# A change to a kernel

A Trainium2 kernel in raw Bass. Each change is traced through the code before it is run; then its result is given, and at the end why.

## The inputs

From the reference program:

~~~python
kernel_name = 'mk_gnn_ffn_d1_gnn_r32_80f084'
~~~

The reference program's inputs, by name, type and shape:

~~~text
x: float32 [3125, 256]
src: int32 [53125]
dst: int32 [53125]
edge_attr_16: float32 [53125, 16]
L0_gnn_ee_w1: float32 [5, 16, 256]
L0_gnn_ee_b1: float32 [5, 256]
L0_gnn_ee_w2: float32 [5, 256, 256]
L0_gnn_ee_b2: float32 [5, 256]
L0_gnn_eps: float32 [5]
L0_gnn_mlp_w1: float32 [5, 256, 512]
L0_gnn_mlp_b1: float32 [5, 512]
L0_gnn_bn1_g: float32 [5, 512]
L0_gnn_bn1_b: float32 [5, 512]
L0_gnn_mlp_w2: float32 [5, 512, 256]
L0_gnn_mlp_b2: float32 [5, 256]
L0_gnn_bn_g: float32 [5, 256]
L0_gnn_bn_b: float32 [5, 256]
L0_ffn_sW1: float32 [256, 256]
L0_ffn_sb1: float32 [256]
L0_ffn_sW2: float32 [256, 128]
L0_ffn_sb2: float32 [128]
L0_ffn_sW3: float32 [128, 256]
L0_ffn_sb3: float32 [256]
L0_ffn_eW1: float32 [4, 256, 128]
L0_ffn_eb1: float32 [4, 128]
L0_ffn_eW2: float32 [4, 128, 64]
L0_ffn_eb2: float32 [4, 64]
L0_ffn_eW3: float32 [4, 64, 256]
L0_ffn_eb3: float32 [4, 256]
L0_ffn_gW: float32 [256, 4]
L0_ffn_gb: float32 [4]
~~~

## The kernel

This version passes the check below. Parts that the changes do not touch are left out, as marked.

~~~python
import concourse.bass as bass
from concourse import mybir
from contextlib import ExitStack
F32 = mybir.dt.float32
F32R = mybir.dt.float32r
I32 = mybir.dt.int32
ALU = mybir.AluOpType
ACT = mybir.ActivationFunctionType
AX = mybir.AxisListType.X
ds = bass.ds
N, D, DE, L, E = 3125, 256, 16, 5, 53125
D2 = 2 * D
TP = 125
NT = N // TP
# ... lines 15 to 19 left out
assert NG % UN == 0 and N == NT * TP and E == EC * TP
# ... lines 21 to 23 left out
BIG = 3.0e38
CH = [(t, min(4, NT - t)) for t in range(0, NT, 4)]
NCH = len(CH)
# ... lines 27 to 32 left out
NBLK = -(-(E + TAIL) // (2 * BLK)) * 2
EP = NBLK * BLK
ATT_B = [(b, min(8, NBLK - b)) for b in range(0, NBLK, 8)]
# ... lines 36 to 38 left out
V_B1, V_G1, V_BB1, V_B2, V_G2, V_BB2, V_EPS, V_FLOOR, NV = 0, 4, 8, 12, 14, 16, 18, 19, 20
NE, EH1, EH2, SH1, SH2 = 4, 128, 64, 256, 128
class Link:
    def __init__(self, eng, sem, base=0):
        self.eng, self.sem, self.base, self.n = eng, sem, base, 0
# ... lines 44 to 47 left out
def gnn_moe_kernel(nc, x, src, dst, edge_attr, ee_w1, ee_b1, ee_w2, ee_b2, eps, mlp_w1, mlp_b1,
# ... lines 49 to 51 left out
    with ctx:
        def sb(name, shape, dt=F32):
            return ctx.enter_context(nc.sbuf_tensor(name, shape, dt))
        def sem(name):
            return ctx.enter_context(nc.semaphore(name))
# ... lines 57 to 59 left out
        table = nc.dram_tensor("node_table", [N, D], F32, kind="Internal").ap()
        h = sb("h", [128, NT, D])
        agg = sb("agg", [128, NT, D])
        u = sb("u", [128, 4, N])
        u_flat = u[:, :, :].rearrange("p f n -> p (f n)")
        agg_flat = agg[:, :, :].rearrange("p t d -> p (t d)")
        z2 = agg_flat[:, 0:2 * N].rearrange("p (f n) -> p f n", f=2)
        node_tab = u_flat[:, 0:NT * D].rearrange("p (t d) -> p t d", d=D)
        yT = u_flat[:, 0:2 * N].rearrange("p (f n) -> p f n", f=2)
        ATT_W = NBLK * Q * DE
        att_all = u_flat[:, 0:ATT_W].rearrange("p (b q w) -> p b q w", q=Q, w=DE)
# ... lines 71 to 76 stand in the diff
        ones = sb("ones", [128, 128])
        part_id = sb("part_id", [128, 1])
        w1_high = sb("w1_high", [128, 1])
        w1_low = sb("w1_low", [128, 1])
        vec_all = sb("vec_all", [128, L, NV])
# ... lines 82 to 101 left out
        def carve(*shape):
# ... lines 103 to 106 left out
            assert carve.at <= NT * D
# ... lines 108 to 116 left out
        w1_raw = sb("w1_raw", [KA, D])
        w1_h = sb("w1_h", [KA, D], F32R)
        w1_l = sb("w1_l", [KA, D], F32R)
        w1_s = sb("w1_s", [KA, D], F32R)
        w2_raw = sb("w2_raw", [128, 2, D])
        w2_h = sb("w2_h", [128, 2, D], F32R)
        w2_l = sb("w2_l", [128, 2, D], F32R)
        b2_all = sb("b2_all", [128, D])
        m1 = sb("m1", [128, 2, D2])
        m2 = sb("m2", [128, 4, D])
# ... lines 127 to 131 left out
        e_sb = sb("e_sb", [128, 4, 2, D])
        msg_h = sb("msg_h", [128, 2, 2, D], F32R)
        msg_l = sb("msg_l", [128, 2, 2, D], F32R)
        pick = sb("pick", [128, 2, 2, TP + 1], F32R)
        zT = sb("zT", [128, 2, 2, 500])
        v = sb("v", [128, 2, 4, 500])
        st1 = sb("st1", [128, 4, NCH, 6])
        st2 = sb("st2", [128, 2, NCH, 6])
        mv = sb("mv", [128, NT, 2])
        st_ln = sb("st_ln", [128, NT, 6])
        r_a, r_b, r_y, r_t, r_s, r_o = (sb(f"r{k}", [128, NT]) for k in range(6))
        sW1_s = sb("sW1_s", [128, 2, SH1])
        sW2_s = sb("sW2_s", [128, 2, SH2])
        sW3_s = sb("sW3_s", [128, D])
        eW1_s = sb("eW1_s", [128, NE, 2, EH1])
        eW2_s = sb("eW2_s", [128, NE, 2 * EH2])
        eW3_s = sb("eW3_s", [128, 2, D])
# ... lines 149 to 154 left out
        b_out = sb("b_out", [1 + NE, D])
        lg = sb("lg", [128, NT, NE])
        pr = sb("pr", [128, NT, NE])
        rk = sb("rk", [128, NE, NT])
        cmp = sb("cmp", [128, NT])
# ... lines 160 to 165 stand in the diff
        ps = ctx.enter_context(nc.psum_tensor("ps", [128, 8, 512], F32))
        edges_in, x_in, vec_in, moe_in = sem("edges_in"), sem("x_in"), sem("vec_in"), sem("moe_in")
# ... lines 168 to 174 left out
        att_here, att_again = sem("att_here"), sem("att_again")
        staged_att = [sem(f"staged_att{b}") for b in range(2)]
        scattered = [sem(f"scattered{b}") for b in range(2)]
        d_pre, d_lay, d_moe = sem("d_pre"), sem("d_lay"), sem("d_moe")
# ... lines 179 to 185 stand in the diff
        m_in = sem("m_in")
        at_in = [sem(f"at_in{b}") for b in range(UN)]
# ... lines 188 to 194 left out
        v_made, z2_mm, z2_ev, bn2_ready = sem("v_made"), sem("z2_mm"), sem("z2_ev"), sem("bn2_ready")
        zn_made, zn_tr = sem("zn_made"), sem("zn_tr")
        xr_in, y_made, y_tr, y_ev0, y_ev1 = sem("xr_in"), sem("y_made"), sem("y_tr"), sem("y_ev0"), sem("y_ev1")
        lg_mm, lg_ev, ex_ask, ex_done, w_made = (sem("lg_mm"), sem("lg_ev"), sem("ex_ask"),
# ... lines 199 to 206 stand in the diff
            link(nc.vector.tensor_tensor(t, y, y, ALU.mult))
            link(nc.vector.tensor_tensor(t, t, a, ALU.mult))
# ... lines 209 to 232 stand in the diff
            eng.wait_ge(flag_made, 1)
            return eng.value_load(unsorted[0:1, 0:1], min_val=0, max_val=E) > 0
        def load_attributes(sp, a, loaded):
            for k, (b0, nb) in enumerate(ATT_B):
                whole = min(b0 + nb, FULL)
                if a is edge_attr:
                    sp.dma_start(att_all[:, b0:whole, :, :].rearrange("p b q w -> p b (q w)"),
                                 a[b0 * BLK:whole * BLK, :].rearrange("(b p q) w -> p b (q w)", p=128, q=Q))\
                        .then_inc(loaded(k), 16)
                else:
                    for b in range(b0, whole):
                        sp.dma_start(att_all[:, b, :, :], a[b * BLK:(b + 1) * BLK, :]
                                     .rearrange("(p q) w -> p q w", q=Q)).then_inc(loaded(k), 16)
                if b0 <= FULL < b0 + nb:
# ... lines 247 to 251 left out
        def loads_of(k):
            b0, nb = ATT_B[k]
            return (1 if b0 < FULL else 0) + (2 if b0 <= FULL < b0 + nb else 0)
        def raw_of(k, half):
            b0, nb = ATT_B[k]
            b0, nb = b0 + half * nb // 2, nb // 2
            return att_all[:, b0:b0 + nb, :, :].rearrange("p b q w -> p (b q) w").unsqueeze(2)\
                .to_broadcast([128, nb * Q, 2, DE])
        def hl_of(k, half):
            return att_hl[:, k % 2, 0:ATT_B[k][1] // 2 * Q, half * 4 * DE:(half + 1) * 4 * DE]\
                .rearrange("p k (a w) -> p k a w", a=2)
        VEC_IN = 16 * (4 * 3 + 2 * 3 + 1)
        def load_edge_weights(sp, l):
# ... lines 265 to 271 left out
            sp.dma_start(b2_all[:, :], ee_b2[ds(l, 1), :].to_broadcast([128, D])).then_inc(w_in, 16)
        W_LOADS = 8
        def edge_weights_high(act, l):
            act.wait_ge(w_in, (l + 1) * 16 * W_LOADS)
            nc.scalar.copy(w1_h[:, :], w1_raw[:, :]).then_inc(w_high, 1)
            nc.scalar.copy(w2_h[:, :, :], w2_raw[:, :, :]).then_inc(w_high, 1)
        def edge_weights_low(link, dve, l):
            vc = nc.vector
            dve.wait_ge(w_high, (l + 1) * 2)
            link(vc.tensor_tensor(w1_l[:, :], w1_raw[:, :], w1_h[:, :].bitcast(F32), ALU.subtract))
            link(vc.tensor_scalar(w1_raw[:, :], w1_h[:, :].bitcast(F32), w1_high[0:KA, :], None, ALU.mult))
            link(vc.scalar_tensor_tensor(out=w1_s[:, :], in0=w1_l[:, :].bitcast(F32), scalar=w1_low[0:KA, :],
                                         in1=w1_raw[:, :], op0=ALU.mult, op1=ALU.add))
            vc.tensor_tensor(w2_l[:, :, :], w2_raw[:, :, :], w2_h[:, :, :].bitcast(F32),
                             ALU.subtract).then_inc(w_ready, 1)
        with nc.Block() as block:
            @block.sync
            def _(sp):
                sp.dma_start(dst_i, dst.rearrange("(p c) -> p c", p=TP)).then_inc(edges_in, 16)
# ... lines 291 to 299 stand in the diff
                    for f in range(k):
                        sp.dma_start(vec_all[:, :, col + f],
                                     a[:, f * 128:(f + 1) * 128].rearrange("l p -> p l")).then_inc(vec_in, 16)
                sp.dma_start(vec_all[:, :, V_EPS], eps.unsqueeze(0).to_broadcast([128, L])).then_inc(vec_in, 16)
                branch = is_unsorted(sp)
                with sp.If(branch):
# ... lines 306 to 319 left out
                    sp.dma_start(ends_d[0:E, :], rec[:, 0:ATT]).then_inc(ends_out, 16)
                    for k in range(len(ATT_B)):
# ... lines 322 to 327 stand in the diff
                moe = [(sW1_s[:, :, :], sW1.rearrange("(k p) f -> p k f", p=128)),
                       (sW2_s[:, :, :], sW2.rearrange("(k p) f -> p k f", p=128)),
# ... lines 330 to 337 left out
                for e in range(NE):
                    half = slice((e % 2) * EH2, (e % 2 + 1) * EH2)
# ... lines 340 to 345 left out
                sp.wait_ge(vec_in, VEC_IN)
                sp.wait_ge(moe_in, 16 * len(moe))
                for b in range(2):
                    sp.wait_ge(att_out[b], 32 * ((len(ATT_B) + 1 - b) // 2))
                sp.wait_ge(ends_out, 32)
            @block.gpsimd
            def _(pool):
                gp = nc.gpsimd
                gp.memset(lower[:, :], 1.0).then_inc(pool_own, 1)
                gp.memset(ones[:, :], 1.0).then_inc(pool_own, 1)
                gp.memset(ident[:, :], 0.0).then_inc(pool_own, 1)
                gp.memset(sel[:, :, :], 0.0).then_inc(pool_own, 1)
                pool.wait_ge(pool_own, 4)
                gp.affine_select(out=ident[:, :], in_=ident[:, :], compare_op=ALU.not_equal, fill=1.0,
                                 base=0, pattern=[[-1, 128]], channel_multiplier=1).then_inc(consts, 1)
                gp.affine_select(out=lower[:, :], in_=lower[:, :], compare_op=ALU.is_gt, fill=0.0,
                                 base=0, pattern=[[1, 128]], channel_multiplier=-1).then_inc(consts, 1)
                gp.affine_select(out=sel[:, :, :].rearrange("p q (r c) -> p q r c", r=2),
                                 in_=sel[:, :, :].rearrange("p q (r c) -> p q r c", r=2),
                                 compare_op=ALU.not_equal, fill=1.0, base=1,
                                 pattern=[[2, 2], [1, 2], [0, EH2]], channel_multiplier=-1).then_inc(consts, 1)
                gp.iota(iota_n[:, :], pattern=[[1, TP]], base=0, channel_multiplier=0,
                        allow_small_or_imprecise_dtypes=True).then_inc(consts, 1)
                gp.iota(part_id[:, :], pattern=[[0, 1]], base=0, channel_multiplier=1,
                        allow_small_or_imprecise_dtypes=True).then_inc(consts, 1)
                gp.iota(g_iota[:, :], pattern=[[1, NG]], base=0, channel_multiplier=0,
                        allow_small_or_imprecise_dtypes=True).then_inc(consts, 1)
                branch = is_unsorted(pool)
                with pool.If(branch):
                    def scatter(k, b, turn):
                        pool.wait_ge(staged, 3 * (k + 1))
                        pool.wait_ge(staged_att[b], 16 * turn)
                        pool.sem_inc(pool_pace)
                        for c in range(SB):
                            gp.indirect_dma_start(
                                rec, bass.IndirectOffsetOnAxis(ap=stage_ix[0:TP, b, c:c + 1], axis=0),
                                stage[0:TP, b, c, :], None).then_inc(scattered[b], 16)
                    with pool.Fori(0, NSB // 2) as i:
# ... lines 384 to 390 stand in the diff
                act.dma_start(ends_d[E:E + TAIL, :].unsqueeze(0), pad).then_inc(ends_out, 16)
                branch = is_unsorted(act)
# ... lines 393 to 407 left out
                    stage_block(NSB - 1, 0)
                with act.Else():
# ... lines 410 to 417 stand in the diff
                    if k >= 2:
                        act.wait_ge(att_tr, k - 1)
                    for half in range(2):
                        nc.scalar.copy(hl_of(k, half)[..., 0:DE].bitcast(F32R), raw_of(k, half)).then_inc(att_high, 1)
                def evacuate(k):
                    b, (b0, nb) = k % 2, ATT_B[k]
# ... lines 424 to 426 left out
                    nc.scalar.copy(att_t[b][:, 0:nb // 2 * BLK].rearrange("p (r c q) -> p r c q", c=128, q=Q),
                                   ps[:, 4 * b:4 * b + nb // 2, :].rearrange("p r (q c) -> p r c q", q=Q))\
                        .then_inc(att_ev, 1)
                    act.wait_ge(att_ev, k + 1)
                    for half in range(2):
                        start, width = (b0 + half * nb // 2) * BLK, nb // 2 * BLK
                        act.dma_start(attr_t[:, start:start + width],
                                      att_t[b][half * 64:(half + 1) * 64, 0:width]).then_inc(att_out[b], 16)
                high_part(0)
                for k in range(len(ATT_B)):
# ... lines 437 to 442 stand in the diff
                link = Link(dve, d_pre)
                vc.memset(eW2_s[:, :, :], 0.0).then_inc(zeros_made, 1)
                vc.memset(att_all[:, FULL:NBLK, :, :], 0.0).then_inc(zeros_made, 1)
                link(vc.memset(pad[:, :, SRC], 0.0))
                vc.memset(pad[:, :, DST], float(2 * N)).then_inc(zeros_made, 1)
# ... lines 448 to 457 left out
                vc.tensor_reduce(breaks[0:TP, 0:1], bucket[:, 0:EC - 1], AX, ALU.add).then_inc(d_pre, 1)
# ... lines 459 to 461 left out
                for b in range(NT):
# ... lines 463 to 465 left out
                    vc.tensor_scalar(m, dst_f, float((b + 1) * TP), 0.0, ALU.is_lt, ALU.add,
                                     accum_out=upto[0:TP, b:b + 1]).then_inc(d_pre, 1)
                dve.wait_ge(d_pre, link.n)
                link(vc.tensor_tensor(breaks[:, 0:1], breaks[:, 0:1], breaks[:, 1:2], ALU.add))
# ... lines 470 to 477 left out
                link(vc.tensor_scalar(cnt_i[:, :], cnt[:, :], float(GS - 1), None, ALU.add))
# ... lines 479 to 482 left out
                link(vc.scalar_tensor_tensor(out=slack[:, :], in0=groups[:, :], scalar=-float(GS), in1=cnt[:, :],
                                             op0=ALU.mult, op1=ALU.add))
                link(vc.tensor_scalar(slack_b[:, :], ones[0:NT, :], slack[:, 0:1], None, ALU.mult))
                dve.wait_ge(groups_summed, 1)
                link(vc.tensor_tensor(groups_end[:, :], groups[:, :], ps[0:NT, 3, 0:1], ALU.add))
# ... lines 488 to 490 left out
                link(vc.scalar_tensor_tensor(out=first_f[:, :], in0=g_iota[0:1, :], scalar=float(GS),
                                             in1=ps[0:1, 4, 0:NG], op0=ALU.mult, op1=ALU.add))
# ... lines 493 to 497 left out
                link(vc.tensor_tensor(w1_high[:, :], w1_high[:, :], w1_low[:, :], ALU.add))
                link(vc.tensor_scalar(w1_low[:, :], w1_high[:, :], -1.0, 1.0, ALU.mult, ALU.add))
                branch = is_unsorted(dve)
                with dve.If(branch):
# ... lines 502 to 505 left out
                    for b in range(1, NT):
                        chain(vc.scalar_tensor_tensor(out=bucket, in0=dst_f, scalar=float(b * TP), in1=bucket,
                                                      op0=ALU.is_ge, op1=ALU.add))
                    chain(vc.memset(offset[:, :], -1.0))
                    chain(vc.tensor_tensor(offset[0:TP, :], offset[0:TP, :], ps[0:TP, 2, 0:NT], ALU.add))
                    chain(vc.tensor_tensor(offset[0:TP, 1:NT], offset[0:TP, 1:NT], ps[0:TP, 6, 0:NT - 1], ALU.add))
                    for b in range(NT):
                        chain(vc.tensor_scalar(mask, bucket, float(b), None, ALU.is_equal))
                        chain(vc.tensor_tensor_scan(prefix, ones_c, mask, 0.0, ALU.mult, ALU.add))
                        chain(vc.tensor_scalar(prefix, prefix, offset[0:TP, b:b + 1], None, ALU.add))
# ... lines 516 to 534 stand in the diff
                pe.wait_ge(consts, 6)
                nc.tensor.matmul(ps[0:NT, 0, 0:1], tile_part[0:TP, :], ones[0:TP, 0:1], start=True, stop=True)
                nc.tensor.matmul(ps[0:1, 1, 0:1], breaks[:, 0:1], ones[:, 0:1], start=True, stop=True)
                nc.tensor.matmul(ps[:, 2, 0:NT], lower[:, :], tile_part[:, :], start=True, stop=True)
                nc.tensor.matmul(ps[:, 6, 0:NT], ones[0:TP, :], upto[0:TP, :], start=True, stop=True)\
                    .then_inc(parts_summed, 1)
                pe.wait_ge(groups_made, 1)
                nc.tensor.matmul(ps[0:NT, 3, 0:1], lower[0:NT, 0:NT], groups[:, :], start=True, stop=True)\
                    .then_inc(groups_summed, 1)
                pe.wait_ge(ended_made, 1)
                nc.tensor.matmul(ps[:, 4, 0:NG], slack_b[:, :], ended[:, :], start=True, stop=True)
                nc.tensor.matmul(ps[:, 5, 0:NG], ones[0:NT, :], ended[:, :], start=True, stop=True)\
                    .then_inc(ended_summed, 1)
                for k, (b0, nb) in enumerate(ATT_B):
                    b = k % 2
                    pe.wait_ge(att_low, 2 * k + 2)
                    if k >= 2:
                        pe.wait_ge(att_ev, k - 1)
                    for r in range(nb // 2):
                        for q in range(Q):
                            last = nc.tensor.transpose(ps[:, 4 * b + r, q * 128:(q + 1) * 128],
                                                       att_hl[:, b, r * Q + q, :], ident[:, :])
                    last.then_inc(att_tr, 1)
# ... lines 558 to 569 left out
        def make_table(engine, t0, nt):
            engine.tensor_tensor(node_tab[0:TP, t0:t0 + nt, :], h[0:TP, t0:t0 + nt, :],
                                 b2_all[0:TP, :].unsqueeze(1).to_broadcast([TP, nt, D]), ALU.add)\
# ... lines 573 to 575 left out
        with nc.Block() as block:
            @block.sync
            def _(sp):
                def load_slots(g, b):
                    first = sp.value_load(first_edge[0:1, ds(g, 1)], min_val=0, max_val=E)
                    sp.dma_start(at[0:4 * DE, b, :].bitcast(F32), attr_t[:, ds(first, GS)]).then_inc(at_in[b], 16)
                    sp.dma_start(meta[:, b, :, :].bitcast(F32), ends_d[ds(first, GS), :]
                                 .rearrange("(j p) w -> p j w", j=2)).then_inc(meta_in[b], 16)
                def store_table(chunks_before):
                    for c, (t0, nt) in enumerate(CH):
                        sp.wait_ge(tab_made, chunks_before + c + 1)
                        sp.dma_start(table.rearrange("(t p) d -> p t d", p=TP)[:, t0:t0 + nt, :],
                                     node_tab[0:TP, t0:t0 + nt, :]).then_inc(tab_out, 16)
                for b in range(UN):
                    load_slots(b, b)
                store_table(0)
                with sp.Fori(0, L) as l:
                    for k in range(2):
                        sp.dma_start(m1[:, k, :], mlp_w1[ds(l, 1), k * 128:(k + 1) * 128, :]
                                     .rearrange("a p f -> (a p) f")).then_inc(m_in, 16)
                    for k in range(4):
                        sp.dma_start(m2[:, k, :], mlp_w2[ds(l, 1), k * 128:(k + 1) * 128, :]
                                     .rearrange("a p f -> (a p) f")).then_inc(m_in, 16)
                    sp.wait_ge(w_ready, l + 1)
                    sp.sem_inc(sp_pace)
                    load_edge_weights(sp, (l + 1) % L)
                    with sp.Fori(1, NIT) as i:
                        for b in range(UN):
                            g = i * UN + b
                            sp.wait_ge(mm1, l * NG + g - (UN - 1))
                            sp.wait_ge(picked, l * NG + g - (UN - 1))
                            sp.wait_ge(msg_high, l * NG + g - (UN - 1))
                            sp.sem_inc(sp_pace)
                            load_slots(g, b)
                    sp.wait_ge(mm1, (l + 1) * NG)
                    sp.wait_ge(picked, (l + 1) * NG)
                    sp.wait_ge(msg_high, (l + 1) * NG)
                    sp.sem_inc(sp_pace)
                    for b in range(UN):
                        load_slots(b, b)
                    store_table((l + 1) * NCH)
            @block.gpsimd
            def _(pool):
                with pool.Fori(0, L) as l:
                    pool.wait_ge(tab_out, (l + 1) * 16 * NCH)
                    pool.sem_inc(pool_pace)
                    def gather(g, i, b):
                        pool.wait_ge(meta_in[b], (l * NIT + i + 1) * 16)
                        pool.wait_ge(e_out, l * NG + g + 1)
                        pool.sem_inc(pool_pace)
                        for j in range(2):
                            nc.gpsimd.indirect_dma_start(
                                e_sb[:, b % 4, j, :], None, table,
                                bass.IndirectOffsetOnAxis(ap=meta[:, b, j, SRC:SRC + 1], axis=0),
                                compute_op=ALU.add).then_inc(gathered[b % 4], 16)
                    with pool.Fori(0, NIT) as i:
                        for b in range(UN):
                            gather(i * UN + b, i, b)
                    for c, (t0, nt) in enumerate(CH):
                        pool.wait_ge(w_in, (l + 2) * 16 * W_LOADS)
                        pool.wait_ge(h_rows, (l + 1) * NT + t0 + nt)
                        make_table(nc.gpsimd, t0, nt)
            def z2_out(act, l, c):
                t0, nt = CH[c]
                n = nt * TP
                for f in range(2):
                    act.wait_ge(z2_mm, l * NCH * 2 + c * 2 + f + 1)
# ... lines 643 to 645 left out
            def _(act):
                with act.Fori(0, L) as l:
# ... lines 648 to 681 left out
                    def z_out(c):
                        n = CH[c][1] * TP
                        act.wait_ge(z_tr, l * NCH + c + 1)
                        if c >= 2:
                            act.wait_ge(u_mm, l * NCH * 4 + (c - 1) * 4)
                        nc.scalar.copy(zT[:, c % 2, 0, 0:n], ps[:, 6, 0:n]).then_inc(z_ev0, 1)
                    z_out(0)
                    for c, (t0, nt) in enumerate(CH):
                        n = nt * TP
                        if c + 1 < NCH:
                            z_out(c + 1)
                        for f in range(4):
                            act.wait_ge(u_mm, l * NCH * 4 + c * 4 + f + 1)
                            nc.scalar.activation(u[:, f, t0 * TP:t0 * TP + n], ps[:, f, 0:n], ACT.Identity,
                                                 bias=vec[:, V_B1 + f:V_B1 + f + 1]).then_inc(u_ev, 1)
                    edge_weights_high(act, l + 1)
                    sqrt_for(act, 128, 4, l * 2 + 2)
                    act.wait_ge(bn1_ready, l + 1)
                    for c, (t0, nt) in enumerate(CH):
                        n = nt * TP
                        if c >= 2:
                            act.wait_ge(z2_mm, l * NCH * 2 + (c - 1) * 2)
                        for f in range(4):
                            nc.scalar.activation(v[:, c % 2, f, 0:n], u[:, f, t0 * TP:t0 * TP + n], ACT.Relu,
                                                 bias=r_o[:, f:f + 1], scale=r_s[:, f:f + 1]).then_inc(v_made, 1)
                        if c >= 1:
                            z2_out(act, l, c - 1)
                    z2_out(act, l, NCH - 1)
                    sqrt_for(act, 128, 2, l * 2 + 3)
                    act.wait_ge(bn2_ready, l + 1)
                    for c, (t0, nt) in enumerate(CH):
                        for f in range(2):
# ... lines 714 to 719 stand in the diff
                link(nc.vector.tensor_tensor(r_t[:, 0:n], mv[:, 0:n, 0], r_s[:, 0:n], ALU.mult))
                nc.vector.tensor_tensor(r_o[:, 0:n], vec[:, v_b:v_b + n], r_t[:, 0:n], ALU.subtract)\
                    .then_inc(ready, 1)
            @block.vector
            def _(dve):
                vc = nc.vector
                for t0, nt in CH:
                    make_table(vc, t0, nt)
                with dve.Fori(0, L) as l:
                    CL = 1 + 14 + 4 + 3
                    link = Link(dve, d_lay, l * CL)
                    link(vc.tensor_copy(vec[:, :], vec_all[:, ds(l, 1), :].rearrange("p a v -> p (a v)")))
# ... lines 732 to 752 left out
                    def add_sums(g, b):
# ... lines 754 to 759 left out
                        dst_tile = agg[0:TP, ds(t, 1), :].rearrange("p a d -> p (a d)")
                        vc.tensor_tensor(dst_tile, dst_tile, ps[0:TP, 4 + b % 2, 0:D], ALU.add).then_inc(added, 1)
                    hidden_low(0, 0)
                    def step(g, i, b):
                        if has(g, 1):
                            hidden_low(g + 1, (b + 1) % 2)
                        if isinstance(g, int) and g < 3:
                            third = slice(g * NT // 3, (g + 1) * NT // 3)
                            vc.tensor_scalar(agg[0:TP, third, :], h[0:TP, third, :], vec[0:TP, V_EPS:V_EPS + 1],
# ... lines 769 to 781 left out
                    def z_out(c):
                        n = CH[c][1] * TP
                        dve.wait_ge(z_tr, l * NCH + c + 1)
                        if c >= 2:
                            dve.wait_ge(u_mm, l * NCH * 4 + (c - 1) * 4)
                        vc.tensor_copy(zT[:, c % 2, 1, 0:n], ps[:, 7, 0:n]).then_inc(z_ev1, 1)
                    z_out(0)
                    for c, (t0, nt) in enumerate(CH):
# ... lines 790 to 792 left out
                        for f in range(4):
                            dve.wait_ge(u_ev, l * NCH * 4 + c * 4 + f + 1)
                            last = vc.bn_stats(st1[:, f, c, :], u[:, f, t0 * TP:t0 * TP + n])
                    link(last)
                    dve.sem_inc(dve_pace)
# ... lines 798 to 802 left out
                    for c, (t0, nt) in enumerate(CH):
                        for f in range(2):
                            dve.wait_ge(z2_ev, l * NCH * 2 + c * 2 + f + 1)
                            last = vc.bn_stats(st2[:, f, c, :], z2[:, f, t0 * TP:(t0 + nt) * TP])
                    link(last)
                    dve.sem_inc(dve_pace)
# ... lines 809 to 812 left out
                    for t in range(NT):
# ... lines 814 to 817 left out
                        last.then_inc(h_rows, 1)
                    dve.wait_ge(h_rows, (l + 2) * NT)
                    assert link.n == CL, link.n
            @block.tensor
            def _(pe):
                with pe.Fori(0, L) as l:
                    pe.wait_ge(w_ready, l + 1)
                    pe.wait_ge(h_rows, (l + 1) * NT)
# ... lines 826 to 847 left out
                    def sums(g, b):
# ... lines 849 to 853 left out
                        for n, (j, m) in enumerate(((0, msg_h), (0, msg_l), (1, msg_h), (1, msg_l))):
                            last = nc.tensor.matmul(ps[0:TP, 4 + s, 0:D], pick[:, s, j, 0:TP], m[:, s, j, :],
# ... lines 856 to 869 left out
                    def z_transposed(c):
                        t0, nt = CH[c]
                        for half in range(2):
                            for t in range(nt):
                                last = nc.tensor.transpose(ps[:, 6 + half, t * TP:(t + 1) * TP],
                                                           agg[0:TP, t0 + t, half * 128:(half + 1) * 128],
# ... lines 876 to 878 left out
                    for c, (t0, nt) in enumerate(CH):
                        n = nt * TP
                        pe.wait_ge(z_ev0, l * NCH + c + 1)
                        pe.wait_ge(z_ev1, l * NCH + c + 1)
                        if c + 1 < NCH:
                            z_transposed(c + 1)
                        for f in range(4):
                            if c >= 1:
                                pe.wait_ge(u_ev, l * NCH * 4 + (c - 1) * 4 + f + 1)
                            for k in range(2):
                                last = nc.tensor.matmul(ps[:, f, 0:n], m1[:, k, f * 128:(f + 1) * 128],
                                                        zT[:, c % 2, k, 0:n], start=(k == 0), stop=(k == 1))
                            last.then_inc(u_mm, 1)
                    for c, (t0, nt) in enumerate(CH):
                        n = nt * TP
                        pe.wait_ge(v_made, l * NCH * 4 + c * 4 + 4)
                        if c >= 2:
                            pe.wait_ge(z2_ev, l * NCH * 2 + (c - 1) * 2)
                        for f in range(2):
# ... lines 898 to 900 left out
                            last.then_inc(z2_mm, 1)
                    for c, (t0, nt) in enumerate(CH):
                        pe.wait_ge(zn_made, l * NCH * 2 + c * 2 + 2)
                        for t in range(t0, t0 + nt):
                            if t >= 4:
                                pe.wait_ge(h_rows, (l + 1) * NT + t - 3)
# ... lines 907 to 910 left out
        with nc.Block() as block:
            @block.sync
            def _(sp):
                for b in range(UN):
                    sp.wait_ge(at_in[b], 16 * (L * NIT + 1))
# ... lines 916 to 922 stand in the diff
                                 agg[0:TP, t0:t0 + nt, :]).then_inc(out_done, 16)
                sp.wait_ge(out_done, 16 * NCH)
            def h1_of(c):
                return zT[:, c % 2, :, :]
            def e1_of(c):
                return v[:, c % 2, :, :]
            h2_all = u_flat[:, 6400:7400].rearrange("p (s n) -> p s n", s=2)
            e2_all = u_flat[:, 7400:9400].rearrange("p (s q n) -> p s q n", s=2, q=2)
            def e2_of(c):
                return e2_all[:, c % 2, :, :]
            def units(c):
                t0, nt = CH[c]
                n = nt * TP
                y = [yT[:, k, t0 * TP:t0 * TP + n] for k in range(2)]
                got = [([(sW1_s[:, k, f * 128:(f + 1) * 128], y[k]) for k in range(2)],
                        sb1_s[:, f:f + 1], h1_of(c)[:, f, 0:n]) for f in range(2)]
                got += [([(eW1_s[:, e, k, :], y[k]) for k in range(2)],
                         eb1_s[:, e:e + 1], e1_of(c)[:, e, 0:n]) for e in range(NE)]
                got += [([(sW2_s[:, k, :], h1_of(c)[:, k, 0:n]) for k in range(2)],
                         sb2_s[:, 0:1], h2_all[:, c % 2, 0:n])]
                got += [([(eW2_s[:, 2 * q + r, :], e1_of(c)[:, 2 * q + r, 0:n]) for r in range(2)],
                         eb2_s[:, q:q + 1], e2_of(c)[:, q, 0:n]) for q in range(2)]
                return got
            @block.vector
# ... lines 947 to 959 stand in the diff
                                     gb_s[0:TP, :].unsqueeze(1).to_broadcast([TP, nt, NE]), ALU.add)\
                        .then_inc(lg_ev, 1)
                dve.wait_ge(lg_ev, NCH)
                mx, sm = r_a[0:TP, 0:NT], r_s[0:TP, 0:NT]
# ... lines 964 to 967 left out
                vc.tensor_tensor(g_, g_, over(mx), ALU.subtract).then_inc(ex_ask, 1)
                dve.wait_ge(ex_done, 1)
                link(vc.tensor_reduce(sm, p_, AX, ALU.add))
# ... lines 971 to 973 left out
                for j in range(NE):
                    for k in range(j + 1, NE):
                        link(vc.tensor_tensor(cmp[0:TP, :], pr[0:TP, :, j], pr[0:TP, :, k], ALU.is_ge))
                        link(vc.tensor_tensor(rk[0:TP, k, :], rk[0:TP, k, :], cmp[0:TP, :], ALU.add))
                        link(vc.tensor_tensor(cmp[0:TP, :], pr[0:TP, :, k], pr[0:TP, :, j], ALU.is_gt))
                        link(vc.tensor_tensor(rk[0:TP, j, :], rk[0:TP, j, :], cmp[0:TP, :], ALU.add))
                link(vc.tensor_reduce(mx, p_, AX, ALU.max))
                vc.tensor_tensor(g_, p_, over(mx), ALU.subtract).then_inc(ex_ask, 1)
# ... lines 982 to 984 left out
                link(vc.tensor_reduce(sm, p_, AX, ALU.add))
                link(vc.reciprocal(sm, sm))
                link(vc.memset(w5[0:TP, :, 0:1], 1.0))
                vc.tensor_tensor(w5[0:TP, :, 1:1 + NE], p_, over(sm), ALU.mult).then_inc(w_made, 1)
                nd = 0
                for c, (t0, nt) in enumerate(CH):
# ... lines 991 to 1000 left out
                    for t in range(t0, t0 + nt):
                        nd += 1
# ... lines 1003 to 1035 stand in the diff
                    for half in range(2):
                        for t in range(nt):
                            last = nc.tensor.transpose(ps[:, 2 * (c % 2) + half, t * TP:(t + 1) * TP],
# ... lines 1039 to 1044 stand in the diff
                        pe.wait_ge(lg_ev, c - 1)
                    for t in range(nt):
                        for k in range(2):
                            last = nc.tensor.matmul(ps[0:TP, 4 + c % 2, t * NE:(t + 1) * NE],
# ... lines 1049 to 1055 stand in the diff
                    if nd >= 4:
                        s, value = readers[nd - 4]
# ... lines 1058 to 1061 left out
                for c, (t0, nt) in enumerate(CH):
                    readers += [(d_ev, 3 * c + k + 1) for k in range(3)]
                    readers += [(out_made, t + 1) for t in range(t0, t0 + nt)]
                for c, (t0, nt) in enumerate(CH):
                    n = nt * TP
                    for k, (terms, _, _) in enumerate(units(c)):
# ... lines 1068 to 1071 left out
                        if na >= 4:
                            pe.wait_ge(a_ev, na - 3)
                        for m, (w, r) in enumerate(terms):
                            last = nc.tensor.matmul(ps[:, na % 4, 0:n], w, r, start=(m == 0),
# ... lines 1076 to 1082 stand in the diff
                                                           w5[0:TP, t0 + t, :], ident[0:TP, 0:TP])
                            last.then_inc(d_mm, 1)
# ... lines 1085 to 1091 left out
                    for t in range(nt):
                        cols = slice(t * TP, (t + 1) * TP)
# ... lines 1094 to 1097 left out
                        for m, (w, r) in enumerate(terms):
                            last = nc.tensor.matmul(ps[0:TP, b, 0:D], w, r, start=(m == 0), stop=(m == 3))
# ... lines 1100 to 1120 left out
~~~

## The check

Each version is built for the chip and then run in the instruction-level simulator with its race detector on. The run must end, and the outputs must be finite and agree with the reference within bounds. A version can fail by a data race, a semaphore race, a deadlock, NaN or inf, wrong values, a read of memory that it has not written, or a refusal by the build. The simulator fills memory that was never written with NaN and refuses most reads of bytes that still belong to an earlier tile.

## Change 1, to the kernel above

~~~diff
--- before.py
+++ after.py
@@ -71,6 +71,8 @@
         scratch = [u_flat[0:TP, ATT_W + k * EC:ATT_W + (k + 1) * EC] for k in range(10)]
         dst_f, bucket, mask, prefix, rank, part, ones_c = scratch[:7]
         src_i, dst_i, place_i = (a.bitcast(I32) for a in scratch[7:])
+        x_rest = u_flat[:, NT * D:]
+        XT = (4 * N - NT * D) // D
         ident = sb("ident", [128, 128])
         iota_n = sb("iota_n", [128, TP])
         lower = sb("lower", [128, 128])
@@ -160,6 +162,9 @@
         w5 = sb("w5", [128, NT, 1 + NE])
         sel = sb("sel", [1 + NE, 2, 128])
         wT = sb("wT", [1 + NE, 2, 500])
+        x_parts = [(x_rest[0:TP, 0:XT * D].rearrange("p (t d) -> p t d", d=D), slice(0, XT)),
+                   (zT[0:TP, :, :, :].rearrange("p s a c -> p (s a c)")[:, 0:(NT - XT) * D]
+                    .rearrange("p (t d) -> p t d", d=D), slice(XT, NT))]
         att_t = [e_sb[:, :, :, :].rearrange("p a b c -> p (a b c)"),
                  v[:, :, :, :].rearrange("p a b c -> p (a b c)")]
         pad = v[0:1, :, :, :].rearrange("p a b c -> p (a b c)")[:, 2048:2048 + 2 * TAIL]            .rearrange("p (n w) -> p n w", w=2)
@@ -179,7 +184,7 @@
         att_loaded = [sem(f"att_loaded{k}") for k in range(len(ATT_B))]
         att_high, att_low, att_tr, att_ev = sem("att_high"), sem("att_low"), sem("att_tr"), sem("att_ev")
         att_out = [sem(f"att_out{b}") for b in range(2)]
-        sqrt_ask, sqrt_done, norm_ready = sem("sqrt_ask"), sem("sqrt_done"), sem("norm_ready")
+        sqrt_ask, sqrt_done = sem("sqrt_ask"), sem("sqrt_done")
         agg_set = sem("agg_set")
         h_rows, tab_made, tab_out = sem("h_rows"), sem("tab_made"), sem("tab_out")
         w_in, w_high, w_ready = sem("w_in"), sem("w_high"), sem("w_ready")
@@ -199,8 +204,8 @@
                                                  sem("ex_done"), sem("w_made"))
         a_mm, a_ev, d_mm, d_ev = sem("a_mm"), sem("a_ev"), sem("d_mm"), sem("d_ev")
         out_made, out_done = sem("out_made"), sem("out_done")
-        def rsqrt(link, dve, var, rows, n, asked):
-            a, b, y, t = (r[0:rows, 0:n] for r in (r_a, r_b, r_y, r_t))
+        def rsqrt(link, dve, var, rows, n, asked, c0=0):
+            a, b, y, t = (r[0:rows, c0:c0 + n] for r in (r_a, r_b, r_y, r_t))
             link(nc.vector.tensor_scalar(a, var, EPS, None, ALU.add))
             nc.vector.reciprocal(b, a).then_inc(sqrt_ask, 1)
             dve.wait_ge(sqrt_done, asked)
@@ -209,24 +214,23 @@
             link(nc.vector.tensor_scalar(t, t, -0.5, 1.5, ALU.mult, ALU.add))
             link(nc.vector.tensor_tensor(y, y, t, ALU.mult))
             return y
-        def sqrt_for(act, rows, n, asked):
+        def sqrt_for(act, rows, n, asked, c0=0):
             act.wait_ge(sqrt_ask, asked)
-            nc.scalar.activation(r_y[0:rows, 0:n], r_b[0:rows, 0:n], ACT.Sqrt).then_inc(sqrt_done, 1)
-        def norm_stats(link, dve, a, asked, ready):
-            for t in range(NT):
+            nc.scalar.activation(r_y[0:rows, c0:c0 + n], r_b[0:rows, c0:c0 + n], ACT.Sqrt).then_inc(sqrt_done, 1)
+        def norm_stats(link, a, t0, nt):
+            for t in range(t0, t0 + nt):
                 nc.vector.bn_stats(st_ln[0:TP, t, :], a[0:TP, t, :]).then_inc(link.sem, 1)
-            link.n += NT
+            link.n += nt
+        def norm_scales(link, dve, t0, nt, asked):
             dve.wait_ge(link.sem, link.base + link.n)
-            for t in range(NT):
+            for t in range(t0, t0 + nt):
                 nc.vector.bn_aggr(mv[0:TP, t, :], st_ln[0:TP, t, :]).then_inc(link.sem, 1)
-            link.n += NT
+            link.n += nt
             dve.wait_ge(link.sem, link.base + link.n)
-            rsqrt(link, dve, mv[0:TP, :, 1], TP, NT, asked)
-            dve.sem_inc(ready)
-        def norm_apply(pool, a, o, nth, ready, made):
-            pool.wait_ge(ready, nth)
-            for t in range(NT):
-                nc.gpsimd.tensor_scalar(o[0:TP, t, :], a[0:TP, t, :], mv[0:TP, t, 0:1], r_y[0:TP, t:t + 1],
+            rsqrt(link, dve, mv[0:TP, t0:t0 + nt, 1], TP, nt, asked, t0)
+        def norm_apply(a, o, t0, nt, made):
+            for t in range(t0, t0 + nt):
+                nc.vector.tensor_scalar(o[0:TP, t, :], a[0:TP, t, :], mv[0:TP, t, 0:1], r_y[0:TP, t:t + 1],
                                         ALU.subtract, ALU.mult).then_inc(made, 1)
         ctx.enter_context(nc.allow_non_contiguous_dma(reason="small vectors and slot records"))
         def is_unsorted(eng):
@@ -291,9 +295,9 @@
                 sp.dma_start(dst_next[0:TP - 1, :], dst[EC:E].rearrange("(p c) -> p c", c=EC)[:, 0:1])\
                     .then_inc(edges_in, 16)
                 sp.dma_start(src_i, src.rearrange("(p c) -> p c", p=TP)).then_inc(edges_in, 16)
-                sp.dma_start(h[0:TP, :, :], x.rearrange("(t p) d -> p t d", p=TP)).then_inc(x_in, 16)
                 sp.wait_ge(zeros_made, 3)
                 load_attributes(sp, edge_attr, lambda k: att_loaded[k])
+                sp.dma_start(h[0:TP, :, :], x.rearrange("(t p) d -> p t d", p=TP)).then_inc(x_in, 16)
                 load_edge_weights(sp, 0)
                 for col, k, a in ((V_B1, 4, mlp_b1), (V_G1, 4, bn1_g), (V_BB1, 4, bn1_b),
                                   (V_B2, 2, mlp_b2), (V_G2, 2, bn_g), (V_BB2, 2, bn_b)):
@@ -322,6 +326,9 @@
                         sp.wait_ge(att_loaded[k], 16 * loads_of(k))
                     load_attributes(sp, rec[:, ATT:RW], lambda k: att_again)
                     sp.wait_ge(att_again, 16 * (FULL + 2))
+                for k in range(len(ATT_B)):
+                    sp.wait_ge(att_loaded[k], 16 * loads_of(k))
+                    sp.sem_inc(att_here)
                 for k in range(len(ATT_B)):
                     sp.wait_ge(att_loaded[k], 16 * loads_of(k))
                     sp.sem_inc(att_here)
@@ -384,7 +391,6 @@
                         scatter(2 * i, 0, i + 1)
                         scatter(2 * i + 1, 1, i + 1)
                     scatter(NSB - 1, 0, NSB // 2 + 1)
-                norm_apply(pool, h, h, 1, norm_ready, h_rows)
             @block.scalar
             def _(act):
                 act.wait_ge(zeros_made, 3)
@@ -410,8 +416,6 @@
                     act.wait_ge(ends_made, 2)
                     act.dma_start(ends_d[0:E, :].rearrange("(p c) w -> p c w", p=TP), ends[0:TP, :, :])\
                         .then_inc(ends_out, 16)
-                edge_weights_high(act, 0)
-                sqrt_for(act, TP, NT, 1)
                 def high_part(k):
                     b0, nb = ATT_B[k]
                     act.wait_ge(att_here, k + 1)
@@ -437,6 +441,9 @@
                     if k + 1 < len(ATT_B):
                         high_part(k + 1)
                     evacuate(k)
+                    if k == NCH:
+                        sqrt_for(act, TP, NT, 1)
+                edge_weights_high(act, 0)
             @block.vector
             def _(dve):
                 vc = nc.vector
@@ -516,19 +523,27 @@
                         chain(vc.tensor_tensor(part, mask, prefix, ALU.mult))
                         chain(vc.tensor_tensor(rank, rank, part, ALU.add))
                     vc.tensor_copy(place_i, rank).then_inc(places_made, 1)
-                dve.wait_ge(vec_in, VEC_IN)
-                link(vc.tensor_scalar(vec_all[:, :, V_EPS], vec_all[:, :, V_EPS], 1.0, None, ALU.add))
-                link(vc.memset(vec_all[:, :, V_FLOOR], 0.0))
-                link(vc.memset(vec_all[:, L - 1:L, V_FLOOR], -BIG))
-                edge_weights_low(link, dve, 0)
-                dve.wait_ge(x_in, 16)
-                norm_stats(link, dve, h, 1, norm_ready)
-                for k, (b0, nb) in enumerate(ATT_B):
+                def low_parts(k):
                     for half in range(2):
                         dve.wait_ge(att_high, 2 * k + half + 1)
                         hl = hl_of(k, half)
                         vc.tensor_tensor(hl[..., DE:2 * DE], raw_of(k, half), hl[..., 0:DE], ALU.subtract)\
                             .then_inc(att_low, 1)
+                for k in range(len(ATT_B)):
+                    low_parts(k)
+                    if k == 1:
+                        dve.wait_ge(x_in, 16)
+                    if 1 <= k <= NCH:
+                        norm_stats(link, h, *CH[k - 1])
+                    if k == NCH:
+                        norm_scales(link, dve, 0, NT, 1)
+                for c in CH:
+                    norm_apply(h, h, *c, h_rows)
+                edge_weights_low(link, dve, 0)
+                dve.wait_ge(vec_in, VEC_IN)
+                link(vc.tensor_scalar(vec_all[:, :, V_EPS], vec_all[:, :, V_EPS], 1.0, None, ALU.add))
+                link(vc.memset(vec_all[:, :, V_FLOOR], 0.0))
+                link(vc.memset(vec_all[:, L - 1:L, V_FLOOR], -BIG))
             @block.tensor
             def _(pe):
                 pe.wait_ge(parts_made, 2)
@@ -714,6 +729,10 @@
                             a = z2[:, f, t0 * TP:(t0 + nt) * TP]
                             nc.scalar.activation(a, a, ACT.Identity, bias=r_o[:, f:f + 1],
                                                  scale=r_s[:, f:f + 1]).then_inc(zn_made, 1)
+                act.wait_ge(v_made, L * NCH * 4)
+                act.wait_ge(z2_mm, L * NCH * 2)
+                for rows, tiles in x_parts:
+                    act.dma_start(rows, x.rearrange("(t p) d -> p t d", p=TP)[:, tiles, :]).then_inc(xr_in, 16)
             def bn_affine(link, dve, n, v_g, v_b, asked, ready):
                 y = rsqrt(link, dve, mv[:, 0:n, 1], 128, n, asked)
                 link(nc.vector.tensor_tensor(r_s[:, 0:n], y, vec[:, v_g:v_g + n], ALU.mult))
@@ -916,7 +935,6 @@
                     sp.wait_ge(meta_in[b], 16 * (L * NIT + 1))
                 sp.wait_ge(w_in, 16 * W_LOADS * (L + 1))
                 sp.wait_ge(tab_out, 16 * NCH * (L + 1))
-                sp.dma_start(node_tab[0:TP, :, :], x.rearrange("(t p) d -> p t d", p=TP)).then_inc(xr_in, 16)
                 for c, (t0, nt) in enumerate(CH):
                     sp.wait_ge(out_made, t0 + nt)
                     sp.dma_start(out.rearrange("(t p) d -> p t d", p=TP)[:, t0:t0 + nt, :],
@@ -947,13 +965,26 @@
             def _(dve):
                 vc = nc.vector
                 link = Link(dve, d_moe)
-                dve.wait_ge(xr_in, 16)
-                link(vc.tensor_tensor(h[0:TP, :, :], h[0:TP, :, :], node_tab[0:TP, :, :], ALU.add))
-                norm_stats(link, dve, h, 2 * L + 2, norm_ready)
+                dve.wait_ge(xr_in, 32)
+                dve.wait_ge(tab_out, 16 * NCH * (L + 1))
+                for rows, tiles in x_parts:
+                    link(vc.tensor_tensor(h[0:TP, tiles, :], h[0:TP, tiles, :], rows, ALU.add))
+                for c in CH:
+                    norm_stats(link, h, *c)
+                norm_scales(link, dve, 0, NT, 2 * L + 2)
+                def y_out(c):
+                    t0, nt = CH[c]
+                    dve.wait_ge(y_tr, c + 1)
+                    vc.tensor_copy(yT[:, 1, t0 * TP:(t0 + nt) * TP], ps[:, 2 * (c % 2) + 1, 0:nt * TP])\
+                        .then_inc(y_ev1, 1)
+                norm_apply(h, agg, *CH[0], y_made)
+                norm_apply(h, agg, *CH[1], y_made)
+                y_out(0)
                 for c, (t0, nt) in enumerate(CH):
-                    n = nt * TP
-                    dve.wait_ge(y_tr, c + 1)
-                    vc.tensor_copy(yT[:, 1, t0 * TP:t0 * TP + n], ps[:, 2 * (c % 2) + 1, 0:n]).then_inc(y_ev1, 1)
+                    if c + 2 < NCH:
+                        norm_apply(h, agg, *CH[c + 2], y_made)
+                    if c + 1 < NCH:
+                        y_out(c + 1)
                     dve.wait_ge(lg_mm, c + 1)
                     vc.tensor_tensor(lg[0:TP, t0:t0 + nt, :],
                                      ps[0:TP, 4 + c % 2, 0:nt * NE].rearrange("p (t e) -> p t e", e=NE),
@@ -1003,33 +1034,34 @@
                         dve.wait_ge(d_mm, nd)
                         vc.tensor_tensor(agg[0:TP, t, :], ps[0:TP, 4 + (nd - 1) % 4, 0:D], h[0:TP, t, :],
                                          ALU.add).then_inc(out_made, 1)
-            @block.gpsimd
-            def _(pool):
-                norm_apply(pool, h, agg, 2, norm_ready, y_made)
             @block.scalar
             def _(act):
                 sqrt_for(act, TP, NT, 2 * L + 2)
+                act.wait_ge(tab_out, 16 * NCH * (L + 1))
                 for c, (t0, nt) in enumerate(CH):
                     n = nt * TP
                     act.wait_ge(y_tr, c + 1)
                     nc.scalar.copy(yT[:, 0, t0 * TP:t0 * TP + n], ps[:, 2 * (c % 2), 0:n]).then_inc(y_ev0, 1)
-                for k in range(2):
-                    act.wait_ge(ex_ask, k + 1)
+                def exp_for(k):
+                    act.wait_ge(ex_ask, k)
                     nc.scalar.activation(pr[0:TP, :, :], lg[0:TP, :, :], ACT.Exp).then_inc(ex_done, 1)
+                exp_for(1)
                 na = 0
                 for c, (t0, nt) in enumerate(CH):
                     if c >= 2:
                         act.wait_ge(out_made, CH[c - 1][0])
                     for _, bias, where in units(c):
+                        if na == 4:
+                            exp_for(2)
                         na += 1
                         act.wait_ge(a_mm, na)
                         nc.scalar.activation(where, ps[:, (na - 1) % 4, 0:nt * TP], ACT.Relu, bias=bias)\
                             .then_inc(a_ev, 1)
             @block.tensor
             def _(pe):
-                pe.wait_ge(y_made, NT)
-                for c, (t0, nt) in enumerate(CH):
-                    n = nt * TP
+                def y_transposed(c):
+                    t0, nt = CH[c]
+                    pe.wait_ge(y_made, t0 + nt)
                     if c >= 2:
                         pe.wait_ge(y_ev0, c - 1)
                         pe.wait_ge(y_ev1, c - 1)
@@ -1039,6 +1071,11 @@
                                                        agg[0:TP, t0 + t, half * 128:(half + 1) * 128],
                                                        ident[0:TP, 0:TP])
                     last.then_inc(y_tr, 1)
+                y_transposed(0)
+                for c, (t0, nt) in enumerate(CH):
+                    n = nt * TP
+                    if c + 1 < NCH:
+                        y_transposed(c + 1)
                     pe.wait_ge(y_ev0, c + 1)
                     pe.wait_ge(y_ev1, c + 1)
                     if c >= 2:
@@ -1049,7 +1086,6 @@
                                                     yT[:, k, (t0 + t) * TP:(t0 + t + 1) * TP], gW_s[:, k, :],
                                                     start=(k == 0), stop=(k == 1))
                     last.then_inc(lg_mm, 1)
-                pe.wait_ge(w_made, 1)
                 na, nd = 0, 0
                 def bank_d():
                     nonlocal nd
@@ -1076,7 +1112,9 @@
                                                     stop=(m == len(terms) - 1))
                         last.then_inc(a_mm, 1)
                         na += 1
-                        if k == 1:
+                        if k == len(units(c)) - 1:
+                            if c == 0:
+                                pe.wait_ge(w_made, 1)
                             b = bank_d()
                             for t in range(nt):
                                 last = nc.tensor.transpose(ps[0:1 + NE, b, t * TP:(t + 1) * TP],
~~~

### Trace

1. Hunks in order.
- `x_rest`: a new view of `u_flat` from column `NT * D`; `XT`: the number of tiles that fit there.
- `x_parts`: two views, over `x_rest` and over `zT`.
- `norm_ready` is dropped. `rsqrt` and `sqrt_for` gain `c0`. `norm_stats` is split, and `norm_apply` moves from Pool to Vector.
- First block, SP: the x load moves behind the attribute loads, and the `att_here` loop stands twice.
- First block, other engines: Pool's `norm_apply` goes. Act moves `edge_weights_high` and `sqrt_for`. Vector interleaves `low_parts` with statistics, then does apply, weights, vectors.
- Second block, Act: two x DMAs after the layer loop, on `xr_in`.
- Third block: SP's x load is removed, Vector pipelines `norm_apply` with `y_out`, Pool is removed, Act moves the second Exp to `na == 4`, PE pipelines transposes and moves the `w_made` wait and w5 transpose to the last unit.

2. Geometry. N = 3125, so `u_flat` has 12500 columns; NT * D = 6400. XT = 6100 // 256 = 23, which uses columns 6400 to 12287. The last 2 tiles need 512 of the 2000 columns of `zT`. The slices 0:23 and 23:25 cover NT = 25. Both stay in bounds and start at partition 0, as `h` does, so the add has its two SBUF inputs in the same quadrant.

3. `att_here`. SP now runs the pair `wait_ge(att_loaded[k], ...)`, `sem_inc(att_here)` twice. Could Act's `act.wait_ge(att_here, k + 1)` pass early? The first pass gives value k+1 only after load k; the second starts when every load has landed and only adds counts above `len(ATT_B)`. All increments come from one sequencer in order. In the unsorted branch `att_again` is waited before either pass. The printed waits ask only for lower bounds, so the surplus is harmless.

4. First block, cycle check. CH has 7 chunks, so NCH = 7. NBLK is at least 104, which gives at least 13 entries in ATT_B, so `k == NCH` does occur.
- k = 0: Vector runs `low_parts(0)`, whose `att_high` 1 and 2 come from Act's `high_part(0)`.
- k = 1: it waits `x_in` 16, then takes statistics of tiles 0 to 3. SP issues that load before anything that depends on Vector's later work.
- k = 7: Vector finishes `low_parts(7)` (`att_low` 16), takes statistics of tile 24, and `norm_scales` raises `sqrt_ask` to 1 and waits `sqrt_done`. Act meanwhile does `high_part(8)`, needing `att_tr` 7, then `evacuate(7)`, needing the transposes of k = 7. PE gets these from `att_low` 16, already given. Act then reaches `sqrt_for(act, TP, NT, 1)`. No cycle.
- Then Vector resumes at k = 8 with `att_high` 17 and 18, already issued.

5. Statistics order. Each `bn_stats` increments `d_pre`, `link.n` grows by 4 six times and by 1 once, and `norm_scales` waits the full sum before `bn_aggr`. No `link` call stands between them that would wait on a smaller count. The second wait covers `bn_aggr`, and the `link` calls of `rsqrt` precede `norm_apply`. Link's body is left out; the earlier code used the same chain to publish `norm_ready`. Tile t of `h` is overwritten in place after its statistics completed.

6. `edge_weights_low(link, dve, 0)` now waits `w_high` 2, which Act gives after its attribute loop. What Act's tail waits for from Vector is the attribute transposes, whose `low_parts` Vector has finished. The vector-table edits stand behind `vec_in` still. Closed.

7. Who orders `h` from the first block to `make_table(vc, ...)` in the second? Neither version waits `h_rows` there. Before, Pool wrote `h` and Vector read it with only the block boundary between; now the writer is Vector itself, with the linked weight and vector work between and the same boundary. PE still waits `h_rows` at NT, and 25 increments are made.

8. Early x DMAs. They overwrite `u` from column 6400 and part of `zT` while the second block is still ending.
- Readers of `u`: Vector's `bn_stats`, before `bn1_ready`, which Act waited; and Act's Relu, covered by `act.wait_ge(v_made, L * NCH * 4)` = 140, the exact total.
- `zT` is read by PE for `u_mm`; Act waited the last chunk's `u_mm` at f = 3 inside the loop. Vector's writes to `zT` precede `u_mm` through `z_ev1`.
- The last table build writes `node_tab`, columns 0 to 6399, which does not meet 6400 onward.
The DMAs are issued from Act, go to SBUF, and stay far below the descriptor limit the Trainium skill states in its DMA page. Closed by these waits.

9. Third block start. Two DMAs give `xr_in` 32 and Vector waits for 32; the full total means all data landed, by the same page. The linked adds finish before the statistics. Later, `h2_all` (6400:7400), `e2_all` (7400:9400) and `zT` as h1 overwrite x bytes: Act writes them after `sqrt_for(..., 2 * L + 2)`, whose `sqrt_ask` follows the linked adds. `sqrt_ask` totals 1 + 2L + 1 = 2L + 2. `yT` is columns 0 to 6249 and clashes only with the table store; Act and Vector each wait `tab_out` first.

10. Transpose pipeline. Vector applies chunks 0 and 1, then `y_out(0)`.
- c = 0: PE transposes 0 (banks 0, 1) and 1 (banks 2, 3), waits both `y_ev` at 1, and makes `lg_mm` 1. Vector applies chunk 2, does `y_out(1)`, and then waits `lg_mm` 1.
- c = 1: PE's transposes of chunk 2 need `y_made` 12, given, and `y_ev` 1 for banks 0 and 1.
- c = 5: chunk 6 needs `y_made` 25, given by Vector at c = 4; Vector's `y_out(6)` follows.
- c = 6: Vector adds nothing and waits `lg_mm` 7.
Act and Vector read banks 2*(c%2) and the next one while PE fills the other pair; logits use 4 and 5, with `lg_ev` c - 1 before reuse. No collision and no cycle.

11. Experts start early. PE begins units without `w_made`; banks 0 to 3 were all evacuated, since PE waited both `y_ev` at 7. Act does `exp_for(1)`, four units, then `exp_for(2)`. Vector's path to `ex_ask` 2 needs only `ex_done` 1. PE at na = 4 waits `a_ev` 1, already coming. For c = 0, after the ninth unit (k = 8), PE waits `w_made` before its first `bank_d()`, so bank 4 is not written while logits are read. `w_made` needs `ex_done` 2 from Act at na = 4, which needs `a_mm` 4 and `ex_ask` 2. `pr` is overwritten after Vector's linked reads.

12. Moving the w5 transpose from k = 1 to k = 8 leaves it first of each chunk's three `d_ev` uses in the printed order, so `readers` still matches. The broadcast matmuls sit in left-out lines behind it. For c = 1, nd = 7 would wait `out_made` 1, which Vector gives from earlier d results. Removing Pool from the block leaves no waiter on Pool: its `y_made` increments are now Vector's, 25 of them.

13. Nothing found stands. The riskiest access is the x DMA into live `u` and `zT`, closed by the `v_made` total, `bn1_ready` and the per-chunk `u_mm` waits. The doubled `att_here` loop is only redundant. The forecast is that the version passes, with some doubt left for unprinted aliases.

Verdict before the run: it passes the check (chance of passing: 88 in 100).

### Result

The version passed the check.

## Why change 1 passed

A near version failed with a data race:

~~~text
RaceCondition: Single-core race (core 0)
WRITE(u) without proper synchronization with prior op READ(u) that updates tab_out to 624, but this WRITE only waited on tab_out >= 560. The prior op is SDMA packets on HWDGE queue of SP (qSPDynamicHW) engines 0,1,2,3,4 (#2516 on engine 0).
Prior Instruction I-2293 :  SP DMACopy wait:S[tab_made]>=R[SP_tmp_2290] out=[dt.float32@node_table_set+384000:[[256, 125], [32000, 4], [1, 256]]] in=[dt.float32@u_set+3072:[[12500, 125], [256, 4], [1, 256]]] queue=qSPDynamicHW mode=Copy oob_is_err=True cce_op=AluOpType.bypass single_packet=False ant_dge_precooked=True  update:S[tab_out]+=16
[cut]
~~~

From that version to this one:

~~~diff
--- before.py
+++ after.py
@@ -967,4 +967,5 @@
                 link = Link(dve, d_moe)
                 dve.wait_ge(xr_in, 32)
+                dve.wait_ge(tab_out, 16 * NCH * (L + 1))
                 for rows, tiles in x_parts:
                     link(vc.tensor_tensor(h[0:TP, tiles, :], h[0:TP, tiles, :], rows, ALU.add))
@@ -1037,11 +1038,13 @@
             def _(act):
                 sqrt_for(act, TP, NT, 2 * L + 2)
+                act.wait_ge(tab_out, 16 * NCH * (L + 1))
                 for c, (t0, nt) in enumerate(CH):
                     n = nt * TP
                     act.wait_ge(y_tr, c + 1)
                     nc.scalar.copy(yT[:, 0, t0 * TP:t0 * TP + n], ps[:, 2 * (c % 2), 0:n]).then_inc(y_ev0, 1)
-                for k in range(2):
-                    act.wait_ge(ex_ask, k + 1)
+                def exp_for(k):
+                    act.wait_ge(ex_ask, k)
                     nc.scalar.activation(pr[0:TP, :, :], lg[0:TP, :, :], ACT.Exp).then_inc(ex_done, 1)
+                exp_for(1)
                 na = 0
                 for c, (t0, nt) in enumerate(CH):
@@ -1049,4 +1052,6 @@
                         act.wait_ge(out_made, CH[c - 1][0])
                     for _, bias, where in units(c):
+                        if na == 4:
+                            exp_for(2)
                         na += 1
                         act.wait_ge(a_mm, na)
~~~

The change could most easily have broken at the reuse of `u_flat` by `yT` (columns 0 to 6249) while the last table store still reads `node_tab` (0 to 6399). Before, SP waited `tab_out` at `16 * NCH * (L + 1)`, then loaded x into `node_tab`, and Vector waited for that load through `xr_in`. Change 1 removes the load and takes x on Act into `x_rest` and `zT`, so `xr_in` no longer follows the store. SP's own wait remains, but it holds back neither Act nor Vector.

The added `wait_ge(tab_out, 16 * NCH * (L + 1))` on Vector and on Act restores the order. The bound is 16 * 7 * 6 = 672.

The near version lacked both waits. Its message says the write had waited for only 560, which is Pool's last gather wait, 5 * 16 * 7. The store it raced with brings `tab_out` to 624, the fourth of the last seven, and reads from column 3072 (t0 = 12). The message is cut before the writer; likely it is Vector's first `y_out`, on columns 3125 to 3624. The rule, from the message and the code: unless the overwrite is ordered behind that read in another way, a wait must reach the count of the DMA that reads the bytes before they are overwritten.

On a chip. No chip run of this version is shown, and a pass in the simulator leaves that open.

The trace in hindsight. The forecast was right. Step 9 decided it: "`yT` is columns 0 to 6249 and clashes only with the table store; Act and Vector each wait `tab_out` first". The near run shows that clash is real. Step 13 ranked the x DMA as riskiest; the waits it names hold (140 for `v_made`), but the near version broke at the store that step 9 closed. Step 4 leans on BLK, which is in left-out lines, though 512 fits the printed shapes; step 5 on Link's body; step 12 on the left-out broadcast lines. On the paths that this run executed, the pass settles those doubts for the simulator, along with the doubled `att_here` loop of step 3 and the unprinted aliases of step 13.

To carry over. When a change moves a DMA load to another buffer or queue, list what its semaphore used to order besides its own data, such as an earlier store still reading the old buffer, and check that each later writer of that buffer is ordered after the store's full count, by its own wait or through another engine that has waited for it.
